# A change to a kernel

A Trainium2 kernel in raw Bass. Each change is traced through the code before it is run; then its result is given, and at the end why.

## The inputs

From the reference program:

~~~python
kernel_name = 'mk_seq_preln_d1_jaxref_r8_f91847'
_drawn_inputs = setup_inputs
def setup_inputs(seed: int=0):
    np.random.seed(seed)
    _w = jnp.asarray
    def _L0_attn_setup():
        import jax, jax.numpy as jnp
        import numpy as np
        H = 8
        LN_EPS = 1e-05
        key = jax.random.key(seed)
        ks = jax.random.split(key, 4)
        B, S, D = (4, 256, 128)
        x = jax.random.normal(ks[0], (B, S, D), dtype=jnp.float32)
        sc = 1.0 / np.sqrt(D)
        Wq = jax.random.normal(ks[1], (D, D), dtype=jnp.float32) * sc
        Wk = jax.random.normal(ks[2], (D, D), dtype=jnp.float32) * sc
        Wv = jax.random.normal(ks[3], (D, D * H), dtype=jnp.float32) * sc
        return {'x': x, 'Wq': Wq, 'bq': jnp.zeros((D,), jnp.float32), 'Wk': Wk, 'bk': jnp.zeros((D,), jnp.float32), 'Wv': Wv, 'bv': jnp.zeros((D * H,), jnp.float32), 'gamma': jnp.ones((D,), jnp.float32), 'beta': jnp.zeros((D,), jnp.float32)}
    _L0_attn_in = _L0_attn_setup()
    def _L0_ffn_setup():
        import jax, jax.numpy as jnp
        import numpy as np
        E = 8
        TOP_K = 2
        D = 128
        DFF = 4 * D
        key = jax.random.key(seed)
        ks = jax.random.split(key, 6)
        b, s = (4, 128)
        x = jax.random.normal(ks[0], (b, s, D), dtype=jnp.float32)
        centroids = jax.random.normal(ks[1], (E, D), dtype=jnp.float32)
        W1 = jax.random.normal(ks[2], (E, D, DFF), dtype=jnp.float32) * (1.0 / np.sqrt(D))
        b1 = jax.random.normal(ks[3], (E, DFF), dtype=jnp.float32) * 0.01
        W2 = jax.random.normal(ks[4], (E, DFF, D), dtype=jnp.float32) * (1.0 / np.sqrt(DFF))
        b2 = jax.random.normal(ks[5], (E, D), dtype=jnp.float32) * 0.01
        return {'x': x, 'centroids': centroids, 'W1': W1, 'b1': b1, 'W2': W2, 'b2': b2}
    _L0_ffn_in = _L0_ffn_setup()
    _d = {'L0_attn_x': _L0_attn_in['x'], 'L0_attn_Wq': _L0_attn_in['Wq'], 'L0_attn_bq': _L0_attn_in['bq'], 'L0_attn_Wk': _L0_attn_in['Wk'], 'L0_attn_bk': _L0_attn_in['bk'], 'L0_attn_Wv': _L0_attn_in['Wv'], 'L0_attn_bv': _L0_attn_in['bv'], 'L0_attn_gamma': _L0_attn_in['gamma'], 'L0_attn_beta': _L0_attn_in['beta'], 'L0_ffn_centroids': _L0_ffn_in['centroids'], 'L0_ffn_W1': _L0_ffn_in['W1'], 'L0_ffn_b1': _L0_ffn_in['b1'], 'L0_ffn_W2': _L0_ffn_in['W2'], 'L0_ffn_b2': _L0_ffn_in['b2']}
    _x0 = _d['L0_attn_x']
    _d['L0_attn_x'] = jax.random.normal(jax.random.fold_in(jax.random.key(seed), 1), (32, 256, 128), dtype=_x0.dtype)
    del _x0
    return _d
def setup_inputs(seed=0):
    import zlib
    import numpy as np
    out = dict(_drawn_inputs(seed))
    spreads = {'L0_attn_bq': (0.0, 0.1),
     'L0_attn_bk': (0.0, 0.8),
     'L0_attn_bv': (0.0, 0.1),
     'L0_attn_gamma': (1.0, 0.2),
     'L0_attn_beta': (0.0, 0.1)}
    factors = {'L0_ffn_b1': 8.0, 'L0_ffn_b2': 8.0}
    for name, (base, spread) in spreads.items():
        noise = np.random.default_rng([zlib.crc32(name.encode()), seed]).standard_normal(out[name].shape)
        drawn = base * np.exp(spread * noise) if base else spread * noise
        out[name] = jnp.asarray(drawn.astype(out[name].dtype))
    for name, factor in factors.items():
        out[name] = (out[name] * factor).astype(out[name].dtype)
    return out
~~~

## The kernel

This version passes the check below. Parts that the changes do not touch are left out, as marked.

~~~python
from contextlib import ExitStack
import concourse.bass as bass
from concourse import mybir
ALU = mybir.AluOpType
ACT = mybir.ActivationFunctionType
AX = mybir.AxisListType
F32 = mybir.dt.float32
F32R = mybir.dt.float32r
BF16 = mybir.dt.bfloat16
I32 = mybir.dt.int32
U32 = mybir.dt.uint32
P = 128
B, S, D = 32, 256, 128
H = 8
DK = D // H
EPS = 1e-5
TILES = B * S // P
PAIR = 2
RING = 4
M_ROW = 96
E = 8
DFF = 4 * D
FC = DFF // P
TOP_K = 2
SLOTS = 512
ROWS = B * S
REGION = ROWS + SLOTS
FFN_TILES = (ROWS * TOP_K + E * (SLOTS - 1)) // SLOTS
WIDTH = D + 2
def build(nc, x_in, Wq, bq, Wk, bk, Wv, bv, gamma, beta, cent, W1, b1, W2, b2, out):
    with ExitStack() as ctx:
        def sb(name, shape, dt=F32):
            return ctx.enter_context(nc.sbuf_tensor(name, shape, dt))
        def sem(name):
            return ctx.enter_context(nc.semaphore(name))
        X1 = sb("X1", [P, TILES, D])
        q_stack = [sb(f"q_stack{n}", [P, H, S], F32R) for n in range(RING)]
        k_stack = [sb(f"k_stack{n}", [P, H, S], F32R) for n in range(RING)]
        probs = [sb(f"probs{n}", [P, H, 2, S]) for n in range(2)]
        v_aug = [sb(f"v_aug{n}", [P, 4, H, 32]) for n in range(2)]
        q_hi = [sb(f"q_hi{n}", [P, 512], F32R) for n in range(2)]
        q_lo = [sb(f"q_lo{n}", [P, 512], F32R) for n in range(2)]
        k_hi = [sb(f"k_hi{n}", [P, 512], F32R) for n in range(2)]
        k_lo = [sb(f"k_lo{n}", [P, 512], F32R) for n in range(2)]
        xnT = [sb(f"xnT{n}", [P, 512]) for n in range(2)]
        z = sb("z", [P, 4, D])
        row_max = [sb(f"row_max{n}", [P, 2, H]) for n in range(2)]
        neg_maxT = [sb(f"neg_maxT{n}", [H, S], F32R) for n in range(2)]
        att = [sb(f"att{n}", [P, 2, 8, 32]) for n in range(2)]
        rden = [sb(f"rden{n}", [P, 2, 8]) for n in range(2)]
        att_n = [sb(f"att_n{n}", [P, 2, 8, DK]) for n in range(2)]
# ... lines 52 to 54 left out
        neg_mean = sb("neg_mean", [P, 4])
# ... lines 56 to 67 left out
        bv_s = sb("bv_s", [P, D])
        bq_c = sb("bq_c", [P, 1])
        bk_c = sb("bk_c", [P, 1])
        gamma_c = sb("gamma_c", [P, 1])
# ... lines 72 to 92 left out
        before = sb("before", [P, P], BF16)
# ... lines 94 to 119 left out
        pad_start = sb("pad_start", [P, E], I32)
        pad_rows = sb("pad_rows", [P, SLOTS // P, WIDTH])
        slots = nc.dram_tensor("slots", (E * REGION + SLOTS, WIDTH), F32).ap()
        b_all = sb("b_all", [P, E, FC + 1])
        b_cur = [sb(f"b_cur{n}", [P, FC + 1]) for n in range(4)]
        tick = [sb(f"tick{n}", [P, 1]) for n in range(2)]
        gate_row = [sb(f"gate_row{n}", [P, SLOTS // P, 2]) for n in range(4)]
        y_tile = [sb(f"y_tile{n}", [P, SLOTS // P, WIDTH]) for n in range(4)]
        ps_max = [ctx.enter_context(nc.psum_tensor(f"ps_max{n}", [P, 2, S], F32)) for n in range(2)]
        ps_st = [ctx.enter_context(nc.psum_tensor(f"ps_st{n}", [P, 2, S], F32)) for n in range(2)]
        ps_av = ctx.enter_context(nc.psum_tensor("ps_av", [P, 2, S], F32))
        ps_proj = ctx.enter_context(nc.psum_tensor("ps_proj", [P, 512], F32))
        ps_mv = ctx.enter_context(nc.psum_tensor("ps_mv", [P, 512], F32))
        ps_route = ctx.enter_context(nc.psum_tensor("ps_route", [P, 512], F32))
# ... lines 134 to 140 left out
        mv_ready = sem("mv_ready")
        var_ready = sem("var_ready")
        rstd_ready = sem("rstd_ready")
        shift_ready, shift2_ready = sem("shift_ready"), sem("shift2_ready")
        z_ready = sem("z_ready")
        zT_ready = sem("zT_ready")
        xnT_ready = sem("xnT_ready")
        q_proj, k_proj, v_proj = sem("q_proj"), sem("k_proj"), sem("v_proj")
        q_hi_ready, q_lo_ready = sem("q_hi_ready"), sem("q_lo_ready")
        k_hi_ready, k_lo_ready = sem("k_hi_ready"), sem("k_lo_ready")
        v_ready = sem("v_ready")
        stack_placed = [sem(f"stack_placed{n}") for n in range(RING)]
# ... lines 153 to 169 left out
        y_loaded = [sem(f"y_loaded{n}") for n in range(4)]
# ... lines 171 to 196 left out
        GATING = 13
        def wait(eng, s, value):
            if not isinstance(value, int) or value > 0:
                eng.wait_ge(s, value)
        class Period:
            def __init__(self, i, r):
                self.i, self.r, self.fixed = i, r, isinstance(i, int)
                self.odd = r % 2 == 1
            def batch(self, lag):
                o = self.r - lag
                b = self.i * 4 + o
                if self.fixed and not 0 <= b < B:
                    return None
                return b, self.i + o // 4, o % 4
            def pair(self, lead):
                o = self.r + lead
                assert o % 2 == 0
                n = self.i * 2 + o // 2
                if self.fixed and not 0 <= n < B // 2:
                    return None
                return n, (o // 2) % 2
        def same_parity(t, lead):
            return t.i + (t.r + lead) // 4
        def periods(eng, body):
            for j in range(-4, 12):
                body(Period(j // 4, j % 4))
            with eng.Fori(3, 7) as i:
                for r in range(4):
                    body(Period(i, r))
            for j in range(28, 40):
                body(Period(j // 4, j % 4))
        def cols(t, first, count):
            pattern = "p h t s -> p (h t s)" if len(t.shape) == 4 else "p h s -> p (h s)"
            return t[:].rearrange(pattern)[:, first * 512:(first + count) * 512]
        w1_raw = [cols(probs[0], n, 1) for n in range(2)]
        w2_raw = [cols(probs[0], 2 + n, 1) for n in range(2)]
        h_f32 = [cols(probs[1], n, 1) for n in range(2)]
        oT = [cols(probs[1], 2 + n, 1) for n in range(2)]
        res = [cols(probs[1], 4 + n, 1) for n in range(2)]
        w1_hi = [cols(q_stack[0], n, 1) for n in range(2)]
        w2_hi = [cols(q_stack[0], 2 + n, 1) for n in range(2)]
        w1_lo = [cols(q_stack[1], n, 1) for n in range(2)]
        w2_lo = [cols(q_stack[1], 2 + n, 1) for n in range(2)]
        y_hi = [cols(q_stack[2], n, 1) for n in range(2)]
        y_lo = [cols(q_stack[2], 2 + n, 1) for n in range(2)]
        h_hi = [[cols(k_stack[n], f, 1) for f in range(FC)] for n in range(2)]
        h_lo = [[cols(k_stack[2 + n], f, 1) for f in range(FC)] for n in range(2)]
        ps_h = [ps_st[n][:].rearrange("p a s -> p (a s)") for n in range(2)] + [ps_proj[:], ps_mv[:]]
        ps_o = [ps_max[n][:].rearrange("p a s -> p (a s)") for n in range(2)]
        ps_y = ps_av[:].rearrange("p a s -> p (a s)")
        ps_t = ps_route[:]
        class Step:
            def __init__(self, i, r):
                self.i, self.r, self.fixed = i, r, isinstance(i, int)
            def tile(self, lead):
                o = self.r + lead
                n = self.i * 4 + o
                if self.fixed and not 0 <= n < FFN_TILES:
                    return None
                return n, self.i + o // 4, o % 4
        def steps(eng, body):
            last = (FFN_TILES - 3) // 4
            for t in range(-2, 4):
                body(Step(t // 4, t % 4))
            with eng.Fori(1, last) as i:
                for r in range(4):
                    body(Step(i, r))
            for t in range(4 * last, FFN_TILES + 2):
                body(Step(t // 4, t % 4))
        def since(n, back):
            return not isinstance(n, int) or n >= back
        def loads(i, r, ring):
            return 16 * (i + 1) if ring == 4 else 16 * (i * 2 + r // 2 + 1)
        def tile_of(n, c):
            return X1[:, bass.ds(n * 4 + c, 1), :].rearrange("p o d -> p (o d)")
        def pad(eng, experts):
            for e in experts:
                start = eng.value_load(pad_start[0:1, e:e + 1], min_val=e * REGION, max_val=e * REGION + ROWS)
                eng.dma_start(slots[bass.ds(start, SLOTS), :].rearrange("(c p) w -> p c w", p=P),
                              pad_rows[:]).then_inc(padded, 16)
        block = ctx.enter_context(nc.Block())
        @block.sync
        def _(sp):
            xt = x_in.rearrange("b (c p) d -> p (b c) d", p=P)
            out_t = out.rearrange("b (c p) d -> p (b c) d", p=P)
            def load_x(n, par):
                sp.dma_start(X1[:, bass.ds(n * 4, 4), :], xt[:, bass.ds(n * 4, 4), :]).then_inc(x_loaded[par], 16)
            load_x(0, 0)
            sp.dma_start(cent_raw[:], cent).then_inc(cent_loaded, 16)
            sp.dma_start(gamma_c[:], gamma.rearrange("(p o) -> p o", o=1)).then_inc(norm_loaded, 16)
            sp.dma_start(beta_c[:], beta.rearrange("(p o) -> p o", o=1)).then_inc(norm_loaded, 16)
            sp.dma_start(Wq_raw[:], Wq).then_inc(qk_loaded, 16)
            sp.dma_start(bq_c[:], bq.rearrange("(h d o) -> d h o", h=H, o=1), allow_slow_non_contiguous=True).then_inc(qk_loaded, 16)
            sp.dma_start(Wk_raw[:], Wk).then_inc(qk_loaded, 16)
            sp.dma_start(bk_c[:], bk.rearrange("(h d o) -> d h o", h=H, o=1), allow_slow_non_contiguous=True).then_inc(qk_loaded, 16)
            load_x(1, 1)
            sp.dma_start(Wv_raw[:], Wv).then_inc(v_loaded, 16)
            sp.dma_start(bv_raw[:], bv.rearrange("(o n) -> o n", o=1).broadcast_to([P, D * H])).then_inc(v_loaded, 16)
            def body(t):
                if not t.odd:
                    p = t.pair(4)
                    if p and not (t.fixed and p[0] < 2):
                        wait(sp, bn_ready, 4 * (p[0] - 1))
                        load_x(*p)
                nb = t.batch(-1)
                if nb:
                    b, bi, slot = nb
                    n = bi * 2 + slot // 2
                    par = (slot // 2) % 2
                    wait(sp, q_lo_ready, n + 1)
                    wait(sp, k_lo_ready, n + 1)
                    if t.fixed and b < RING:
                        sp.wait_ge(q_rest_ready, b + 1)
                        sp.wait_ge(k_rest_ready, b + 1)
                    wait(sp, st_ready, 8 * b - 24)
                    half = slice((slot % 2) * S, (slot % 2) * S + S)
                    for part, (qs, ks) in enumerate(((q_hi, k_hi), (q_lo, k_hi), (q_hi, k_lo))):
                        for stack, src in ((q_stack, qs), (k_stack, ks)):
                            sp.dma_start(
                                stack[slot][part * DK:(part + 1) * DK, :, :].rearrange("p h s -> p (h s)").bitcast(F32),
                                src[par][:, half].bitcast(F32)).then_inc(stack_placed[slot], 16)
                nb = t.batch(4)
                if nb:
                    b = nb[0]
                    wait(sp, x1_ready, b + 1)
                    sp.dma_start(out_t[:, bass.ds(b * 2, 2), :], X1[:, bass.ds(b * 2, 2), :]).then_inc(x1_stored, 16)
            for f in range(FC):
                sp.dma_start(b_all[:, :, f:f + 1], b1.rearrange("e (f p o) -> f p e o", p=P, o=1)[f],
# ... lines 325 to 329 left out
            def load_w(n, i, r, w, dst, loaded, free):
                e = sp.value_load(table[0:1, bass.ds(n, 1), 1:2].rearrange("p a b -> p (a b)"), min_val=0, max_val=E - 1)
                if since(n, 2):
                    sp.wait_ge(free, n - 1)
                sp.dma_start(dst(r % 2), w[bass.ds(e, 1)].rearrange(
                    "e d f -> d (e f)" if w is W1 else "e (f p) d -> p (e f) d", p=P)).then_inc(loaded[r % 2], 16)
            def load_w1(n, i, r):
                load_w(n, i, r, W1, lambda par: w1_raw[par], w1_loaded, w1_lo_ready)
            def load_w2(n, i, r):
                load_w(n, i, r, W2, lambda par: w2_raw[par].rearrange("p (f d) -> p f d", f=FC), w2_loaded, w2_lo_ready)
# ... lines 340 to 342 left out
            load_w1(1, 0, 1)
            sp.dma_start(slots.rearrange("(c p) w -> p c w", p=P)[:, E * REGION // P:, :], pad_rows[:]).then_inc(padded, 16)
            def load(t):
                if t.tile(2):
                    n, i, r = t.tile(2)
                    row = sp.value_load(table[0:1, bass.ds(n, 1), 0:1].rearrange("p a b -> p (a b)"), min_val=0, max_val=E * REGION)
                    if not since(n, 1):
                        sp.wait_ge(padded, 16 * (E + 1))
                        for m in range(2):
                            for k in range(TOP_K):
                                sp.wait_ge(scattered[m][k], 64 * B // 4)
                    if since(n, 4):
                        sp.wait_ge(yT2_psum, n - 3)
                        sp.wait_ge(gate_row_ready, n - 3)
                    sp.dma_start(y_tile[r][:], slots[bass.ds(row, SLOTS), :].rearrange("(c p) w -> p c w", p=P)).then_inc(y_loaded[r], 16)
                    if since(n, 2):
                        load_w1(n, i, r)
                if t.tile(1) and since(t.tile(1)[0], 1):
                    load_w2(*t.tile(1))
            steps(sp, load)
        @block.gpsimd
        def _(pool):
# ... lines 365 to 369 left out
            def set_stack(n):
                pool.memset(k_stack[n][:].bitcast(F32), 1.0).then_inc(k_rest_ready, 1)
            def set_v_and_route():
                for n in range(2):
                    pool.memset(v_aug[n][:], 1.0).then_inc(v_rest_ready, 1)
                pool.iota(expert_i[:], pattern=[[1, E]], base=0, channel_multiplier=0).then_inc(iota_ready, 1)
                pool.iota(region_i[:], pattern=[[REGION, E]], base=0, channel_multiplier=0).then_inc(iota_ready, 1)
                pool.iota(token_i[:], pattern=[[P, 4]], base=0, channel_multiplier=1).then_inc(iota_ready, 1)
                pool.iota(tile_i[:], pattern=[[1, FFN_TILES]], base=0, channel_multiplier=0).then_inc(iota_ready, 1)
                pool.memset(ones_bf[:], 1.0).then_inc(route_const, 1)
                pool.memset(ones_e[:], 1.0).then_inc(route_const, 1)
                pool.memset(picked[:], 0.0).then_inc(route_const, 1)
                pool.memset(pad_rows[:], 0.0).then_inc(route_const, 1)
                pool.memset(tick[0][:], 0.0).then_inc(route_const, 1)
                pool.wait_ge(route_const, 5)
                pool.affine_select(out=before[:], in_=ones_bf[:], compare_op=ALU.is_gt, fill=0.0, base=0,
                                   pattern=[[1, P]], channel_multiplier=-1).then_inc(route_const, 1)
                pool.memset(pad_rows[:, :, D + 1].bitcast(I32), 2 * ROWS).then_inc(route_const, 1)
            def body(t):
                ln1 = None if t.odd else t.pair(4)
                ln2 = t.pair(-5) if t.odd else None
                if ln1:
                    wait(pool, var_ready, ln1[0] + 1)
                    wait(pool, z_ready, ln1[0])
                    pool.tensor_tensor(rstd[:], var_e[:], minus_half[:], ALU.pow).then_inc(rstd_ready, 1)
                    wait(pool, rstd_ready, ln1[0] + 1)
                    pool.tensor_tensor(shift[:], neg_mean[:], rstd[:], ALU.mult).then_inc(shift_ready, 1)
                if t.fixed and t.i == -1:
                    set_stack(t.r)
                    if t.r == RING - 1:
                        set_v_and_route()
                nb = t.batch(3)
                if nb:
                    b, bi, slot = nb
                    par = slot % 2
                    wait(pool, rden_ready, b + 1)
                    pool.tensor_tensor(att_n[par][:], att[par][:, :, :, 0:DK],
                                       rden[par][:].unsqueeze(3).to_broadcast([P, 2, 8, DK]),
                                       ALU.mult).then_inc(att_n_ready, 1)
                    wait(pool, att_n_ready, b + 1)
                    xs = X1[:, bass.ds(b * 2, 2), :]
                    pool.tensor_tensor(xs, xs, att_n[par][:].rearrange("p g m d -> p g (m d)"),
                                       ALU.add).then_inc(x1_ready, 1)
                if ln2:
                    wait(pool, var2_ready, ln2[0] + 1)
                    wait(pool, y_ready, ln2[0])
                    pool.tensor_tensor(rstd2[:], var2[:], minus_half[:], ALU.pow).then_inc(rstd2_ready, 1)
                    wait(pool, rstd2_ready, ln2[0] + 1)
                    pool.tensor_tensor(shift2[:], neg_mean2[:], rstd2[:], ALU.mult).then_inc(shift2_ready, 1)
                k, pr = (1, t.pair(-9)) if t.odd else (0, t.pair(-8))
                if pr and not t.odd:
                    wait(pool, slots_known, pr[0] + 1)
                    wait(pool, ticked, pr[0])
                    pool.tensor_tensor(tick[1][:], tick[0][:], tick[0][:], ALU.add).then_inc(ticked, 1)
                if pr:
                    n, par_s = pr
                    for c in range(4):
                        pool.indirect_dma_start(slots, bass.IndirectOffsetOnAxis(slot_idx[par_s][:, k, c:c + 1], 0),
                                                y_row[par_s][k][:, c, :], None).then_inc(scattered[par_s][k], 16)
            periods(pool, body)
# ... lines 430 to 433 left out
            def expert(t):
                if t.tile(1):
                    n, i, r = t.tile(1)
                    e = pool.value_load(table[0:1, bass.ds(n, 1), 1:2].rearrange("p a b -> p (a b)"), min_val=0, max_val=E - 1)
                    if since(n, 4):
                        pool.wait_ge(oT_ready, n - 3)
                    pool.wait_ge(b_loaded, 16 * (FC + 1))
                    pool.tensor_copy(b_cur[r][:], b_all[:, bass.ds(e, 1), :].rearrange("p a b -> p (a b)")).then_inc(b_ready, 1)
                if t.tile(0):
                    n, i, r = t.tile(0)
                    pool.wait_ge(w2_hi_ready, n + 1)
                    if since(n, 2):
                        pool.wait_ge(o_psum, n - 1)
                    pool.tensor_tensor(w2_lo[r % 2], w2_raw[r % 2], w2_hi[r % 2].bitcast(F32), ALU.subtract).then_inc(w2_lo_ready, 1)
                if t.tile(-2):
                    n, i, r = t.tile(-2)
# ... lines 450 to 455 left out
                    pool.wait_ge(ticked, B // 2 + n)
                    pool.tensor_tensor(tick[1][:], tick[0][:], tick[0][:], ALU.add).then_inc(ticked, 1)
                    for c in range(SLOTS // P):
                        pool.indirect_dma_start(
                            out_rows, bass.IndirectOffsetOnAxis(gate_row[r][:, c, 1:2].bitcast(I32), 0),
                            res[par][:, c * P:(c + 1) * P], None, bounds_check=last_row, oob_is_err=False,
                            compute_op=ALU.add).then_inc(added[par], 16)
            steps(pool, expert)
            pool.wait_ge(added[0], 64 * ((FFN_TILES + 1) // 2))
            pool.wait_ge(added[1], 64 * (FFN_TILES // 2))
        @block.scalar
        def _(act):
# ... lines 468 to 475 left out
            def exps(t, h):
                nb = t.batch(2)
                if nb:
                    b, bi, slot = nb
                    if h == 0:
                        wait(act, av_done, 2 * b - 2)
                    wait(act, st_ready, 8 * b + h + 1)
                    act.activation(probs[slot % 2][:, h, :, :], ps_st[h % 2][:], ACT.Exp,
                                   scale=DK ** -0.5).then_inc(exp_done, 1)
            def body(t):
# ... lines 486 to 489 left out
                for h in range(H):
                    exps(t, h)
                    if h in (0, 1) and prep:
                        n = prep[0]
                        if h == 0:
                            wait(act, shift_ready, n + 1)
                            wait(act, zT_ready, n)
                        for c in range(2 * h, 2 * h + 2):
# ... lines 498 to 501 left out
                    if h in (1, 2) and ry:
                        ny, py = ry
                        if h == 1:
                            wait(act, shift2_ready, ny + 1)
                            if not (t.fixed and ny < 2):
                                act.wait_ge(scattered[py][0], 64 * same_parity(t, -6))
# ... lines 508 to 517 left out
                    if h == 1 and t.batch(1):
                        b, bi, slot = t.batch(1)
                        wait(act, maxT_ready, b + 1)
                        if not (t.fixed and b < 2):
                            o = slot - 2
                            act.wait_ge(m_placed[o % 4], 16 * (bi + o // 4 + 1))
# ... lines 524 to 527 left out
                        act.wait_ge(stack_placed[slot], 96 * (bi + 1))
                        act.dma_start(q_stack[slot][M_ROW:M_ROW + 1, :, :].rearrange("p h s -> p (h s)").bitcast(F32),
                                      neg_maxT[slot % 2][:].bitcast(F32)).then_inc(m_placed[slot], 16)
                    if h == 1 and prep_k:
                        n, par = prep_k
                        wait(act, k_proj, n + 1)
                        act.activation(k_hi[par][:], ps_proj[:], ACT.Identity, bias=bk_c[:, 0:1]).then_inc(k_hi_ready, 1)
                    if h == 3 and prep:
                        n, par = prep
                        wait(act, zT_ready, n + 1)
                        wait(act, v_proj, n - 1)
                        act.activation(xnT[par][:], ps_proj[:], ACT.Identity, bias=beta_c[:, 0:1],
                                       scale=gamma_c[:, 0:1]).then_inc(xnT_ready, 1)
                    if h == 5 and prep:
                        n, par = prep
                        wait(act, q_proj, n + 1)
                        if not (t.fixed and n < 2):
                            for o in (t.r + 3 - 4, t.r + 3 - 3):
                                act.wait_ge(stack_placed[o % 4], 96 * (t.i + o // 4 + 1))
                        act.activation(q_hi[par][:], ps_proj[:], ACT.Identity, bias=bq_c[:, 0:1]).then_inc(q_hi_ready, 1)
                    if h == 6 and ry:
                        ny, py = ry
                        wait(act, yT_psum, ny + 1)
                        act.activation(yT[:], ps_route[:], ACT.Copy).then_inc(yT_ready, 1)
                    if h == 7 and ry:
                        wait(act, y_ready, ny + 1)
                        if not (t.fixed and ny < 2):
                            act.wait_ge(scattered[py][1], 64 * same_parity(t, -6))
                        act.activation(y_row[py][1][:, :, 0:D], y_row[py][0][:, :, 0:D], ACT.Copy).then_inc(y_copied, 1)
# ... lines 557 to 560 left out
            def hidden(t, f):
                if t.tile(0):
                    n, i, r = t.tile(0)
# ... lines 564 to 566 left out
                    act.wait_ge(h_psum, 4 * n + f + 1)
                    if not (t.fixed and 4 * n + f < 2):
                        act.wait_ge(h_lo_ready, 4 * n + f - 1)
                    act.activation(h_f32[f % 2], ps_h[f], ACT.Gelu, bias=b_cur[r][:, f:f + 1]).then_inc(h_f32_ready, 1)
                    if f == 0 and since(n, 2):
                        act.wait_ge(o_psum, n - 1)
                    act.activation(h_hi[par][f], ps_h[f], ACT.Gelu, bias=b_cur[r][:, f:f + 1]).then_inc(h_hi_ready, 1)
            def body_b(t):
                hidden(t, 0)
                if t.tile(1):
                    n, i, r = t.tile(1)
                    act.wait_ge(yT2_psum, n + 1)
                    act.activation(y_hi[r % 2], ps_y, ACT.Copy).then_inc(y_hi_ready, 1)
                hidden(t, 1)
                hidden(t, 2)
                hidden(t, 3)
            steps(act, body_b)
        @block.tensor
        def _(pe):
# ... lines 586 to 601 left out
            def st_unit(t, h):
                nb = t.batch(2)
                if nb:
                    b, bi, slot = nb
                    if h == 0:
                        pe.wait_ge(m_placed[slot], 16 * (bi + 1))
                    wait(pe, exp_done, 8 * b + h - 1)
                    for tc in range(2):
                        last = pe.matmul(ps_st[h % 2][:, tc, :], k_stack[slot][:, h, tc * P:(tc + 1) * P],
                                         q_stack[slot][:, h, :], start=True, stop=True)
                    last.then_inc(st_ready, 1)
# ... lines 613 to 631 left out
            def body(t):
                prep = t.pair(3) if t.odd else None
                prep_k = None if t.odd else t.pair(2)
                prep_v = None if t.odd else t.pair(0)
                rank_n = None if t.odd else t.pair(-8)
                route = None if t.odd else t.pair(-6)
                logits_n = t.pair(-7) if t.odd else None
                for k in range(8):
                    max_unit(t, k)
                    if k == 1 and t.batch(1):
                        b, bi, slot = t.batch(1)
                        wait(pe, smax_reduced, 8 * b + 8)
                        wait(pe, neg_maxT_ready, b)
                        if t.odd and t.pair(-1):
                            wait(pe, v_ready, t.pair(-1)[0] + 1)
                        for sc in range(2):
                            last = pe.transpose(ps_mv[0:H, sc * P:(sc + 1) * P], row_max[slot % 2][:, sc, :], ident[:])
                        last.then_inc(maxT_ready, 1)
                    if k == 1 and prep_k:
                        n, par = prep_k
                        wait(pe, q_hi_ready, n + 1)
                        wait(pe, q_lo_ready, n + 1)
                        pe.matmul(ps_proj[:], Wk_p[:], xnT[par][:], start=True, stop=True).then_inc(k_proj, 1)
                    if k == 2 and rank_n:
                        if t.fixed and rank_n[0] == 0:
                            pe.wait_ge(route_const, 7)
                        wait(pe, picked_ready, rank_n[0] + 1)
                        rank = ps_route[:, 0:5 * E]
# ... lines 660 to 663 left out
                                             start=False, stop=(c == 3))
                        last.then_inc(rank_ready, 1)
                    if k == 3 and prep:
                        n, par = prep
                        wait(pe, z_ready, n + 1)
                        wait(pe, k_hi_ready, n)
                        wait(pe, k_lo_ready, n)
                        for c in range(4):
                            last = pe.transpose(ps_proj[:, c * P:(c + 1) * P], z[:, c, :], ident[:])
                        last.then_inc(zT_ready, 1)
                    if k == 5 and prep:
                        n, par = prep
                        if t.fixed and n == 0:
                            pe.wait_ge(qk_ready, 2)
                        wait(pe, xnT_ready, n + 1)
                        pe.matmul(ps_proj[:], Wq_p[:], xnT[par][:], start=True, stop=True).then_inc(q_proj, 1)
                    if k == 6 and route:
                        ny, py = route
# ... lines 682 to 712 left out
            def three(o, w_hi, w_lo, x_hi, x_lo, start, stop):
                pe.matmul(o, w_hi, x_hi, start=start, stop=False)
                pe.matmul(o, w_lo, x_hi, start=False, stop=False)
                return pe.matmul(o, w_hi, x_lo, start=False, stop=stop)
            def body_b(t):
                for f in range(FC):
                    part = slice(f * P, (f + 1) * P)
                    if t.tile(0):
                        n, i, r = t.tile(0)
# ... lines 722 to 730 left out
                    if t.tile(-1):
                        n, i, r = t.tile(-1)
# ... lines 733 to 743 left out
                    if f == 1 and t.tile(-2):
                        n, i, r = t.tile(-2)
# ... lines 746 to 751 left out
                    if f == 0 and t.tile(1):
                        n, i, r = t.tile(1)
                        pe.wait_ge(y_loaded[r], loads(i, r, 4))
                        if since(n, 1):
                            pe.wait_ge(y_lo_ready, n)
                        for c in range(SLOTS // P):
                            last = pe.transpose(ps_y[:, c * P:(c + 1) * P], y_tile[r][:, c, 0:D], ident[:])
                        last.then_inc(yT2_psum, 1)
            steps(pe, body_b)
        @block.vector
        def _(dve):
            dve.memset(q_stack[0][:].bitcast(F32), 0.0).then_inc(q_rest_ready, 1)
            def set_up(r):
                for n in (1, 2) if r == 1 else (3,):
                    dve.memset(q_stack[n][:].bitcast(F32), 0.0).then_inc(q_rest_ready, 1)
                if r == 3:
                    dve.wait_ge(v_loaded, 2 * 16)
                    dve.tensor_reduce(Wv_s[:], Wv_raw[:].rearrange("p (n g) -> p n g", g=8), AX.X, ALU.add).then_inc(wv_ready, 1)
                    dve.tensor_reduce(bv_s[:], bv_raw[:].rearrange("p (n g) -> p n g", g=8), AX.X, ALU.add).then_inc(wv_ready, 1)
            def reduce_unit(t, k):
                nb = t.batch(0)
                if nb:
                    b, bi, slot = nb
                    if k == 0:
                        wait(dve, maxT_ready, b - 1)
                    sc, hp = k // 4, k % 4
                    wait(dve, smax_ready, 8 * b + k + 1)
                    dve.tensor_reduce(row_max[slot % 2][:, sc, 2 * hp:2 * hp + 2], ps_max[k % 2][:], AX.X,
                                      ALU.max).then_inc(smax_reduced, 1)
            def split(n, par, src_ready, hi, lo, lo_ready, hi_ready, bias):
                wait(dve, hi_ready, n + 1)
                dve.scalar_tensor_tensor(out=lo[par][:], in0=ps_proj[:], scalar=bias[:, 0:1], in1=hi[par][:].bitcast(F32),
                                         op0=ALU.add, op1=ALU.subtract).then_inc(lo_ready, 1)
            def own(n, count):
                wait(dve, gating, GATING * n + count)
            def step(ins):
                ins.then_inc(gating, 1)
            def over_e(a):
                return a[:].unsqueeze(2).to_broadcast([P, 4, E])
            def choose(k, n, par):
                if k == 2:
                    wait(dve, expn_ready, n + 1)
                    step(dve.tensor_scalar(den[:], expn[:], 1.0, None, ALU.add))
                if k == 3:
                    own(n, 1)
# ... lines 797 to 814 left out
            def place(k, n, par, t):
                rank = ps_route[:, 0:5 * E].rearrange("p (c e) -> p c e", e=E)
                if k == 0:
                    own(n, 6)
                    wait(dve, rank_ready, n)
                    dve.tensor_tensor(picked[:, 0:4, :], chosen[0][:], chosen[1][:], ALU.add).then_inc(picked_ready, 1)
                    step(dve.tensor_tensor(gate_sum[:], top[:, :, 0], top[:, :, 1], ALU.add))
                if k == 2:
                    own(n, 7)
                    step(dve.reciprocal(gate_rcp[:], gate_sum[:]))
                if k == 3:
# ... lines 826 to 828 left out
                    own(n, 9)
                    dve.tensor_tensor(fill[:], rank[:, 4, :], fill[:], ALU.add).then_inc(filled, 1)
                if k == 4:
                    wait(dve, y_copied, n + 1)
# ... lines 833 to 836 left out
                if k == 5:
                    own(n, 10)
                    step(dve.tensor_scalar(token[:], token[:], float(4 * P), None, ALU.add))
                    for c in range(TOP_K):
                        last = dve.tensor_tensor(slot_sel[c][:], slot_all[:], chosen[c][:], ALU.mult)
                    step(last)
                if k == 6:
                    own(n, 12)
                    for c in range(TOP_K):
                        last = dve.tensor_reduce(slot_f[:, c, :], slot_sel[c][:], AX.X, ALU.add)
                    step(last)
                if k == 7:
                    own(n, 13)
                    if not (t.fixed and n < 2):
                        for c in range(TOP_K):
                            dve.wait_ge(scattered[par][c], 64 * same_parity(t, -8))
                    dve.tensor_copy(slot_idx[par][:], slot_f[:]).then_inc(slots_known, 1)
            def body(t):
                ln1 = None if t.odd else t.pair(4)
                ln2 = t.pair(-5) if t.odd else None
                prep_q = t.pair(3) if t.odd else None
                prep_k = None if t.odd else t.pair(2)
                prep_v = None if t.odd else t.pair(0)
                chn = t.pair(-7) if t.odd else None
                pln = None if t.odd else t.pair(-8)
                for k in range(8):
                    if k == 1 and ln1:
                        wait(dve, bn_ready, 4 * ln1[0] + 4)
# ... lines 865 to 870 left out
                    reduce_unit(t, k)
                    if k == 2 and t.fixed and t.i == -1 and t.odd:
                        set_up(t.r)
                    if k == 2 and t.fixed and t.i == t.r == 0:
                        dve.wait_ge(iota_ready, 4)
                        for dst, src in ((expert_n, expert_i), (region, region_i), (fill, region_i), (token, token_i), (tile_n, tile_i)):
                            dve.tensor_copy(dst[:], src[:]).then_inc(floats_ready, 1)
                    if k == 5 and t.fixed and t.i == t.r == 0:
                        dve.wait_ge(floats_ready, 5)
                    if k == 3 and prep_k:
                        n, par = prep_k
                        split(n, par, k_proj, k_hi, k_lo, k_lo_ready, k_hi_ready, bk_c)
                    if k == 4 and t.batch(3):
                        b, bi, slot = t.batch(3)
                        par = slot % 2
                        wait(dve, av_done, 2 * b + 2)
                        wait(dve, x1_ready, b - 1)
                        dve.transpose(att[par][:].rearrange("p g m d -> p (g m) d"),
# ... lines 889 to 897 left out
                    if k == 1 and ln1:
                        n, par = ln1
                        for c in range(4):
                            last = dve.bn_aggr(mv[:, c, :], bn[:, c, :])
                        last.then_inc(mv_ready, 1)
                        wait(dve, mv_ready, n + 1)
                        dve.tensor_scalar(neg_mean[:], mv[:, :, 0], -1.0, None, ALU.mult)
                        dve.tensor_scalar(var_e[:], mv[:, :, 1], 1.0 + EPS, EPS * EPS, ALU.mult, ALU.add).then_inc(var_ready, 1)
                    if k == 2 and ln2:
                        n = ln2[0]
                        wait(dve, x1_ready, 2 * n + 2)
                        for c in range(4):
                            dve.bn_stats(bn2[:, c, :], tile_of(n, c)).then_inc(bn2_ready, 1)
                    if k == 5 and ln2:
                        n = ln2[0]
                        for c in range(4):
                            last = dve.bn_aggr(mv2[:, c, :], bn2[:, c, :])
                        last.then_inc(mv2_ready, 1)
                        wait(dve, mv2_ready, n + 1)
                        dve.tensor_scalar(neg_mean2[:], mv2[:, :, 0], -1.0, None, ALU.mult)
                        dve.tensor_scalar(var2[:], mv2[:, :, 1], EPS, None, ALU.add).then_inc(var2_ready, 1)
                    if k == 7 and prep_q:
                        n, par = prep_q
                        split(n, par, q_proj, q_hi, q_lo, q_lo_ready, q_hi_ready, bq_c)
                    if k == 6 and prep_v:
                        n, par = prep_v
                        wait(dve, v_proj, n + 1)
                        wait(dve, av_done, 4 * n - 4)
                        dve.tensor_tensor(v_aug[par][:, :, :, 0:DK],
                                          ps_mv[:].rearrange("p (c h d) -> p c h d", c=4, h=H),
                                          bv_s[:].rearrange("p (o h d) -> p o h d", o=1, h=H).to_broadcast([P, 4, H, DK]),
                                          ALU.add).then_inc(v_ready, 1)
                    if chn:
                        choose(k, *chn)
# ... lines 932 to 935 left out
            def make(ins):
                made[0] += 1
                ins.then_inc(tabling, 1)
                dve.wait_ge(tabling, made[0])
            def over_tiles(a):
                return a[:].unsqueeze(1).to_broadcast([P, FFN_TILES, E])
            dve.wait_ge(filled, B // 2)
            make(dve.tensor_tensor(total[:], fill[:], region[:], ALU.subtract))
            make(dve.tensor_scalar(tiles_i[:, 0, :], total[:], float(SLOTS - 1), None, ALU.add))
            make(dve.tensor_scalar(tiles_i[:, 1, :], tiles_i[:, 0, :], SLOTS.bit_length() - 1, None, ALU.arith_shift_right))
            make(dve.tensor_copy(tiles_f[:], tiles_i[:, 1, :]))
# ... lines 947 to 959 left out
            dve.wait_ge(table_ready, 1)
            def lo_part(lo, x, hi, s):
                dve.tensor_tensor(lo, x, hi.bitcast(F32), ALU.subtract).then_inc(s, 1)
            def hi_part(hi, x, loaded, value, s):
                dve.wait_ge(loaded, value)
                dve.tensor_copy(hi, x).then_inc(s, 1)
            def hidden_lo(t, f):
                if t.tile(0):
                    n, i, r = t.tile(0)
                    dve.wait_ge(h_hi_ready, 4 * n + f + 1)
                    lo_part(h_lo[r % 2][f], h_f32[f % 2], h_hi[r % 2][f], h_lo_ready)
            def body_b(t):
                if t.tile(-2):
                    n, i, r = t.tile(-2)
                    dve.wait_ge(o_psum, n + 1)
                    if since(n, 2):
                        dve.wait_ge(o_tok_psum, n - 1)
                    dve.tensor_scalar(oT[r % 2], ps_o[r % 2], b_cur[r][:, FC:FC + 1], None, ALU.add).then_inc(oT_ready, 1)
                if t.tile(1):
                    n, i, r = t.tile(1)
                    hi_part(w1_hi[r % 2], w1_raw[r % 2], w1_loaded[r % 2], loads(i, r, 2), w1_hi_ready)
                hidden_lo(t, 0)
                if t.tile(1):
                    n, i, r = t.tile(1)
                    dve.wait_ge(y_hi_ready, n + 1)
                    lo_part(y_lo[r % 2], ps_y, y_hi[r % 2], y_lo_ready)
                if t.tile(0):
                    n, i, r = t.tile(0)
                    hi_part(w2_hi[r % 2], w2_raw[r % 2], w2_loaded[r % 2], loads(i, r, 2), w2_hi_ready)
                hidden_lo(t, 1)
                if t.tile(1):
                    n, i, r = t.tile(1)
                    dve.wait_ge(w1_hi_ready, n + 1)
                    lo_part(w1_lo[r % 2], w1_raw[r % 2], w1_hi[r % 2], w1_lo_ready)
                if t.tile(-2):
                    n, i, r = t.tile(-2)
# ... lines 996 to 1003 left out
                if t.tile(-1):
                    n, i, r = t.tile(-1)
                    if since(n, 4):
                        dve.wait_ge(added[r % 2], 64 * (i * 2 + r // 2 - 1))
                    dve.wait_ge(y_loaded[r], loads(i, r, 4))
                    dve.tensor_copy(gate_row[r][:, :, 0], y_tile[r][:, :, D])
                    dve.tensor_copy(gate_row[r][:, :, 1].bitcast(I32), y_tile[r][:, :, D + 1].bitcast(I32)).then_inc(gate_row_ready, 1)
                hidden_lo(t, 3)
            steps(dve, body_b)
_INS = ['L0_attn_x', 'L0_attn_Wq', 'L0_attn_bq', 'L0_attn_Wk', 'L0_attn_bk', 'L0_attn_Wv', 'L0_attn_bv', 'L0_attn_gamma', 'L0_attn_beta',
        'L0_ffn_centroids', 'L0_ffn_W1', 'L0_ffn_b1', 'L0_ffn_W2', 'L0_ffn_b2']
def kernel(**inputs):
# ... lines 1016 to 1021 left out
    for name in _INS:
        a = _np.ascontiguousarray(inputs[name])
        arrays[f"in_{name}_dram"] = a
        args.append(nc.dram_tensor(f"in_{name}_dram", a.shape, _mybir.dt.from_np(a.dtype), kind="ExternalInput").ap())
    args.append(nc.dram_tensor("out_0_dram", (B, S, D), F32, kind="ExternalOutput").ap())
# ... lines 1027 to 1030 left out
~~~

## The check

Each version is built for the chip and then run in the instruction-level simulator with its race detector on. The run must end, and the outputs must be finite and agree with the reference within bounds. A version can fail by a data race, a semaphore race, a deadlock, NaN or inf, wrong values, a read of memory that it has not written, or a refusal by the build. The simulator fills memory that was never written with NaN and refuses most reads of bytes that still belong to an earlier tile.

## Change 1, to the kernel above

~~~diff
--- before.py
+++ after.py
@@ -42,6 +42,8 @@
         q_lo = [sb(f"q_lo{n}", [P, 512], F32R) for n in range(2)]
         k_hi = [sb(f"k_hi{n}", [P, 512], F32R) for n in range(2)]
         k_lo = [sb(f"k_lo{n}", [P, 512], F32R) for n in range(2)]
+        q_f32 = sb("q_f32", [P, 512])
+        k_f32 = sb("k_f32", [P, 512])
         xnT = [sb(f"xnT{n}", [P, 512]) for n in range(2)]
         z = sb("z", [P, 4, D])
         row_max = [sb(f"row_max{n}", [P, 2, H]) for n in range(2)]
@@ -124,7 +126,6 @@
         b_cur = [sb(f"b_cur{n}", [P, FC + 1]) for n in range(4)]
         tick = [sb(f"tick{n}", [P, 1]) for n in range(2)]
         gate_row = [sb(f"gate_row{n}", [P, SLOTS // P, 2]) for n in range(4)]
-        y_tile = [sb(f"y_tile{n}", [P, SLOTS // P, WIDTH]) for n in range(4)]
         ps_max = [ctx.enter_context(nc.psum_tensor(f"ps_max{n}", [P, 2, S], F32)) for n in range(2)]
         ps_st = [ctx.enter_context(nc.psum_tensor(f"ps_st{n}", [P, 2, S], F32)) for n in range(2)]
         ps_av = ctx.enter_context(nc.psum_tensor("ps_av", [P, 2, S], F32))
@@ -233,6 +234,9 @@
         h_f32 = [cols(probs[1], n, 1) for n in range(2)]
         oT = [cols(probs[1], 2 + n, 1) for n in range(2)]
         res = [cols(probs[1], 4 + n, 1) for n in range(2)]
+        rows = SLOTS // P * WIDTH
+        y_tile = [probs[b][:].rearrange("p h t s -> p (h t s)")[:, c:c + rows].rearrange("p (c w) -> p c w", w=WIDTH)
+                  for b, c in ((0, 4 * 512), (0, 4 * 512 + rows), (0, 4 * 512 + 2 * rows), (1, 6 * 512))]
         w1_hi = [cols(q_stack[0], n, 1) for n in range(2)]
         w2_hi = [cols(q_stack[0], 2 + n, 1) for n in range(2)]
         w1_lo = [cols(q_stack[1], n, 1) for n in range(2)]
@@ -354,7 +358,7 @@
                     if since(n, 4):
                         sp.wait_ge(yT2_psum, n - 3)
                         sp.wait_ge(gate_row_ready, n - 3)
-                    sp.dma_start(y_tile[r][:], slots[bass.ds(row, SLOTS), :].rearrange("(c p) w -> p c w", p=P)).then_inc(y_loaded[r], 16)
+                    sp.dma_start(y_tile[r], slots[bass.ds(row, SLOTS), :].rearrange("(c p) w -> p c w", p=P)).then_inc(y_loaded[r], 16)
                     if since(n, 2):
                         load_w1(n, i, r)
                 if t.tile(1) and since(t.tile(1)[0], 1):
@@ -385,6 +389,9 @@
                 pool.affine_select(out=before[:], in_=ones_bf[:], compare_op=ALU.is_gt, fill=0.0, base=0,
                                    pattern=[[1, P]], channel_multiplier=-1).then_inc(route_const, 1)
                 pool.memset(pad_rows[:, :, D + 1].bitcast(I32), 2 * ROWS).then_inc(route_const, 1)
+            def lo_part(n, par, x, hi, lo, hi_ready, lo_ready):
+                wait(pool, hi_ready, n + 1)
+                pool.tensor_tensor(lo[par][:], x[:], hi[par][:].bitcast(F32), ALU.subtract).then_inc(lo_ready, 1)
             def body(t):
                 ln1 = None if t.odd else t.pair(4)
                 ln2 = t.pair(-5) if t.odd else None
@@ -398,6 +405,9 @@
                     set_stack(t.r)
                     if t.r == RING - 1:
                         set_v_and_route()
+                if not t.odd and t.pair(2):
+                    n, par = t.pair(2)
+                    lo_part(n, par, k_f32, k_hi, k_lo, k_hi_ready, k_lo_ready)
                 nb = t.batch(3)
                 if nb:
                     b, bi, slot = nb
@@ -410,6 +420,9 @@
                     xs = X1[:, bass.ds(b * 2, 2), :]
                     pool.tensor_tensor(xs, xs, att_n[par][:].rearrange("p g m d -> p g (m d)"),
                                        ALU.add).then_inc(x1_ready, 1)
+                if t.odd and t.pair(3):
+                    n, par = t.pair(3)
+                    lo_part(n, par, q_f32, q_hi, q_lo, q_hi_ready, q_lo_ready)
                 if ln2:
                     wait(pool, var2_ready, ln2[0] + 1)
                     wait(pool, y_ready, ln2[0])
@@ -531,6 +544,8 @@
                     if h == 1 and prep_k:
                         n, par = prep_k
                         wait(act, k_proj, n + 1)
+                        wait(act, k_lo_ready, n)
+                        act.activation(k_f32[:], ps_proj[:], ACT.Identity, bias=bk_c[:, 0:1])
                         act.activation(k_hi[par][:], ps_proj[:], ACT.Identity, bias=bk_c[:, 0:1]).then_inc(k_hi_ready, 1)
                     if h == 3 and prep:
                         n, par = prep
@@ -544,6 +559,8 @@
                         if not (t.fixed and n < 2):
                             for o in (t.r + 3 - 4, t.r + 3 - 3):
                                 act.wait_ge(stack_placed[o % 4], 96 * (t.i + o // 4 + 1))
+                        wait(act, q_lo_ready, n)
+                        act.activation(q_f32[:], ps_proj[:], ACT.Identity, bias=bq_c[:, 0:1])
                         act.activation(q_hi[par][:], ps_proj[:], ACT.Identity, bias=bq_c[:, 0:1]).then_inc(q_hi_ready, 1)
                     if h == 6 and ry:
                         ny, py = ry
@@ -650,7 +667,6 @@
                     if k == 1 and prep_k:
                         n, par = prep_k
                         wait(pe, q_hi_ready, n + 1)
-                        wait(pe, q_lo_ready, n + 1)
                         pe.matmul(ps_proj[:], Wk_p[:], xnT[par][:], start=True, stop=True).then_inc(k_proj, 1)
                     if k == 2 and rank_n:
                         if t.fixed and rank_n[0] == 0:
@@ -667,7 +683,6 @@
                         n, par = prep
                         wait(pe, z_ready, n + 1)
                         wait(pe, k_hi_ready, n)
-                        wait(pe, k_lo_ready, n)
                         for c in range(4):
                             last = pe.transpose(ps_proj[:, c * P:(c + 1) * P], z[:, c, :], ident[:])
                         last.then_inc(zT_ready, 1)
@@ -778,10 +793,6 @@
                     wait(dve, smax_ready, 8 * b + k + 1)
                     dve.tensor_reduce(row_max[slot % 2][:, sc, 2 * hp:2 * hp + 2], ps_max[k % 2][:], AX.X,
                                       ALU.max).then_inc(smax_reduced, 1)
-            def split(n, par, src_ready, hi, lo, lo_ready, hi_ready, bias):
-                wait(dve, hi_ready, n + 1)
-                dve.scalar_tensor_tensor(out=lo[par][:], in0=ps_proj[:], scalar=bias[:, 0:1], in1=hi[par][:].bitcast(F32),
-                                         op0=ALU.add, op1=ALU.subtract).then_inc(lo_ready, 1)
             def own(n, count):
                 wait(dve, gating, GATING * n + count)
             def step(ins):
@@ -854,8 +865,6 @@
             def body(t):
                 ln1 = None if t.odd else t.pair(4)
                 ln2 = t.pair(-5) if t.odd else None
-                prep_q = t.pair(3) if t.odd else None
-                prep_k = None if t.odd else t.pair(2)
                 prep_v = None if t.odd else t.pair(0)
                 chn = t.pair(-7) if t.odd else None
                 pln = None if t.odd else t.pair(-8)
@@ -877,9 +886,6 @@
                             dve.tensor_copy(dst[:], src[:]).then_inc(floats_ready, 1)
                     if k == 5 and t.fixed and t.i == t.r == 0:
                         dve.wait_ge(floats_ready, 5)
-                    if k == 3 and prep_k:
-                        n, par = prep_k
-                        split(n, par, k_proj, k_hi, k_lo, k_lo_ready, k_hi_ready, bk_c)
                     if k == 4 and t.batch(3):
                         b, bi, slot = t.batch(3)
                         par = slot % 2
@@ -901,6 +907,7 @@
                             last = dve.bn_aggr(mv[:, c, :], bn[:, c, :])
                         last.then_inc(mv_ready, 1)
                         wait(dve, mv_ready, n + 1)
+                        wait(dve, shift_ready, n)
                         dve.tensor_scalar(neg_mean[:], mv[:, :, 0], -1.0, None, ALU.mult)
                         dve.tensor_scalar(var_e[:], mv[:, :, 1], 1.0 + EPS, EPS * EPS, ALU.mult, ALU.add).then_inc(var_ready, 1)
                     if k == 2 and ln2:
@@ -914,11 +921,9 @@
                             last = dve.bn_aggr(mv2[:, c, :], bn2[:, c, :])
                         last.then_inc(mv2_ready, 1)
                         wait(dve, mv2_ready, n + 1)
+                        wait(dve, shift2_ready, n)
                         dve.tensor_scalar(neg_mean2[:], mv2[:, :, 0], -1.0, None, ALU.mult)
                         dve.tensor_scalar(var2[:], mv2[:, :, 1], EPS, None, ALU.add).then_inc(var2_ready, 1)
-                    if k == 7 and prep_q:
-                        n, par = prep_q
-                        split(n, par, q_proj, q_hi, q_lo, q_lo_ready, q_hi_ready, bq_c)
                     if k == 6 and prep_v:
                         n, par = prep_v
                         wait(dve, v_proj, n + 1)
~~~

### Trace

1. Hunks in order.
 - `q_f32`, `k_f32`: new SBUF tensors [P, 512].
 - The four `y_tile` tensors go; `y_tile` becomes four views into `probs[0]` and `probs[1]`, and the load takes `y_tile[r]`.
 - GpSimd gets `lo_part`: for k on even periods (`pair(2)`), for q on odd periods (`pair(3)`).
 - ScalarE writes `k_f32` before `k_hi` and `q_f32` before `q_hi`, after new waits on `k_lo_ready` and `q_lo_ready` at n.
 - TensorE drops its `q_lo_ready` wait before the k projection and its `k_lo_ready` wait before the z transposes.
 - VectorE loses `split` and both calls. It gains `wait(dve, shift_ready, n)` and `wait(dve, shift2_ready, n)`.

2. Space: q_f32 and k_f32 add 4096 bytes per partition, and the old y_tile gave back 4 × 2080 = 8320. The total shrinks.

3. View bounds: `rows` = 4 × 130 = 520, and each probs row holds 8 × 2 × 256 = 4096 floats. In probs[0], w1_raw is 0..1023, w2_raw 1024..2047, and y_tile 0, 1, 2 are 2048..2567, 2568..3087, 3088..3607. In probs[1], h_f32 is 0..1023, oT 1024..2047, res 2048..3071, and y_tile 3 is 3072..3591. Nothing overlaps, all ends lie below 4096, and fp32 starts are element aligned. The uses `y_tile[r][:, c, 0:D]` and `y_tile[r][:, :, D]` index a three-dimensional view as they did the tensor.

4. Can a y_tile load land while attention still reads probs? The load of tile 0 waits `scattered[m][k]` at 64 * 32 // 4 = 512 for all four semaphores: eight pairs per parity, four DMAs each, 16 per DMA, so 512 is the full count. The scatter of pair 15 follows `slots_known` 16, and the y it carries follows LN2 statistics that wait `x1_ready` 2·15 + 2 = 32. x1 of batch 31 follows rden, which VectorE makes after `av_done` 64. All reads of probs are over, and the exps precede them. Tiles 1, 2 and 3 are issued later on the same queue, behind the same waits. Tile 4 reuses slot 0 behind `yT2_psum` 1 and `gate_row_ready` 1, the two readers.

5. Operands of `lo_part`: q_f32, q_hi and q_lo are all SBUF, so GpSimd never touches PSUM, which the Trainium skill's PSUM page forbids. The F32R output with a bitcast F32 input has the form already used for `w2_lo`. Each core works on its own partitions, and the inputs come from ScalarE behind a semaphore.

6. Does `k_hi_ready` cover the k_f32 write, whose activation carries no increment? Both activations are on ScalarE, back to back, and the second carries the increment. The Trainium skill's PSUM page calls the ScalarE queue strict FIFO and has engine-attached increments fire on completion. The later completion therefore stands behind the earlier write. Both read the same bank with the same bias, so lo = f32 − hi is the value `split` formed.

7. Reuse of the single k_f32: for pair n ScalarE waits `k_lo_ready` ≥ n. GpSimd's increment n is the subtraction for pair n−1. For n = 0 the helper skips the wait; for n = 1 it needs 1; in the loop at i = 3, r = 2, pair(2) gives n = 8 and needs 8; the last, n = 15, needs 15. q_f32 is the same with `q_lo_ready`.

8. Reuse of the double-buffered k_lo and q_lo: the placement DMAs of pair n−2 read them. At odd t, ScalarE waits `stack_placed` for batches t−1 and t before q_hi of pair (t+3)/2; these are exactly pair n−2's batches, with all six DMAs (96). GpSimd's q_lo waits q_hi_ready n+1, and its k_lo waits k_hi_ready n+1, issued later by ScalarE. Both are covered.

9. ps_proj without the lo waits: TensorE overwrites it with k after `q_hi_ready` n+1, and q_f32 and q_hi both read before that increment. Its z transposes wait `k_hi_ready` n, which covers k_f32 and k_hi of pair n−1. VectorE no longer reads the bank, so nothing else needed those waits.

10. What did the removed `split` order indirectly on VectorE? It waited q_hi_ready, behind ScalarE's shift_ready wait, which protected neg_mean and var_e. The new `shift_ready` n sits before both writes: GpSimd's shift for pair n−1 follows its read of var_e by `rstd_ready`. Likewise `shift2_ready` n covers neg_mean2 and var2. Other VectorE writes: row_max has `maxT_ready` b−1, att has `x1_ready` b−1, v_aug has `av_done` 4n−4, and slot_idx has scattered.

11. v_aug's first write at t = 0 must follow GpSimd's memsets. `iota_ready` 4 is awaited at k == 2, the iotas are queued after both memsets, and the v write is at k == 6. As for completion, the GPSIMD page warns that consecutive instructions are no barrier among cores, but each instruction completes over all eight cores and a core takes its share in order, so the last iota's completion implies every core's earlier memset.

12. Deadlock, even t: GpSimd waits k_hi before the attention work of batch t−3. Before k_hi, ScalarE needs exps 0 and 1 of batch t−2, `av_done` through batch t−4, neg_maxT of batch t−1 and k_proj. For the y work it needs shift2 from GpSimd at t−1 and scatter k = 0 from t−2. None needs GpSimd at t. TensorE's k_proj needs q_hi of t−1, not q_lo.

13. Deadlock, odd t: q_lo needs q_hi at h = 5, which needs stack_placed of batch t. That placement was issued at the DMA queue's period t−1 and needs k_lo from t−3 and st_ready through batch t−3, reached by period t−1. The queue ahead of it holds x1_ready of batch t−6, made at t−3. GpSimd's own work at t comes after both. VectorE's new waits need GpSimd from t−2 only.

14. Start and end: at t = −4 LN1 of pair 0 skips the shift wait; q of pair 0 is at −3, k at −2, first placement at −1. set_stack(0) precedes them on GpSimd, and set_stack(3) at −1 precedes batch 3's placement at t = 2. After pair 15, `pair` returns None on ScalarE and GpSimd alike, so q and k lo each count 16. Only GpSimd increments them.

15. Phase B reuse of ps_proj: k_hi 16 is followed by k_lo 16, placement, m_placed and the final score matmuls, ahead of TensorE's phase B writes. Left-out parts of `body` and `max_unit` cannot be checked here; the printed dependencies close.

16. Weighing: no fault follows from the printed lines. The riskiest new accesses are the y_tile loads over probs, closed by `sp.wait_ge(scattered[m][k], 64 * B // 4)`, and the rewrites of var_e and neg_mean, closed by `wait(dve, shift_ready, n)`. The forecast is a pass.

Verdict before the run: it passes the check (chance of passing: 88 in 100).

### Result

The version passed the check.

## Why change 1 passed

A near version failed with a data race:

~~~text
RaceCondition: Single-core race (core 0)
WRITE(neg_mean) without proper synchronization with prior op READ(neg_mean) which is Pool instruction #10, but this WRITE is only synchronized with Pool instructions through #4.
Prior Instruction I-1082 :  PL TensorTensor wait:S[rstd_ready]>=1 out=[dt.float32@shift_set:[[4, 128], [1, 4]]] in=[dt.float32@neg_mean_set:[[4, 128], [1, 4]], dt.float32@rstd_set:[[4, 128], [1, 4]]] op=AluOpType.mult  update:S[shift_ready]++1
[cut]
~~~

From that version to this one:

~~~diff
--- before.py
+++ after.py
@@ -908,4 +908,5 @@
                         last.then_inc(mv_ready, 1)
                         wait(dve, mv_ready, n + 1)
+                        wait(dve, shift_ready, n)
                         dve.tensor_scalar(neg_mean[:], mv[:, :, 0], -1.0, None, ALU.mult)
                         dve.tensor_scalar(var_e[:], mv[:, :, 1], 1.0 + EPS, EPS * EPS, ALU.mult, ALU.add).then_inc(var_ready, 1)
@@ -921,4 +922,5 @@
                         last.then_inc(mv2_ready, 1)
                         wait(dve, mv2_ready, n + 1)
+                        wait(dve, shift2_ready, n)
                         dve.tensor_scalar(neg_mean2[:], mv2[:, :, 0], -1.0, None, ALU.mult)
                         dve.tensor_scalar(var2[:], mv2[:, :, 1], EPS, None, ALU.add).then_inc(var2_ready, 1)
~~~

Removing `split` took a wait off VectorE. In the kernel before the change, VectorE reached `wait(dve, hi_ready, n + 1)` for q of pair 0 at t = -3. ScalarE fires that increment only after `wait(act, shift_ready, n + 1)`. So the LN1 write of `neg_mean` for pair 1, at t = -2, stood behind GpSimd's read for pair 0.

The subtraction now runs on GpSimd, and the place where the order could break is the single-buffered `neg_mean`. `wait(dve, shift_ready, n)` orders it directly: the n-th increment comes from the multiply for pair n-1.

The near version lacks that line. Its message names a WRITE of `neg_mean` against the READ in GpSimd's multiply, with `wait:S[rstd_ready]>=1` and `update:S[shift_ready]++1`. That is pair 0, so the write is likely pair 1's. `bn_ready` and `mv_ready` say nothing about GpSimd's read.

`wait(dve, shift2_ready, n)` does the same for `neg_mean2`. A run without only that line was not run.

The rule, from the code and the message: overwriting a single buffer needs a wait that covers the other engine's previous read.

The trace in hindsight. Step 10 decided it: it asked what the removed `split` ordered indirectly and found the two added waits.

Step 13 is false in "st_ready through batch t−3". The line is `wait(sp, st_ready, 8 * b - 24)`. With b = t it asks for 8(t-3), that is batches 0 to t-4, whose last scores are made in period t-2. The requirement is weaker than stated, so the no-deadlock finding stands.

Step 12 places the y work on even periods, though ScalarE's definition of `ry` is left out. Step 4 uses left-out lines for `rden` and `av_done`.

The pass settles, for the simulator, the doubts over deadlock, the `probs` views and the dropped TensorE waits. It settles nothing about ScalarE's unincremented `k_f32` and `q_f32` writes on a chip.

To carry over. When a block is moved off an engine, list the waits that go with it and find which later writes of single buffers on that engine they protected. Here a subtraction's wait on `q_hi_ready` also kept `neg_mean` from being overwritten early.
